# Input and output DMAs split over two queues, the last h group normalised on the Vector engine, nested conditionals in the expert loops, and a new order of attention and gate matmuls with more clock-keeping matmuls

A Trainium2 kernel in raw Bass, reviewed for correctness before it was run.

## The reference

~~~python
import numpy as np
import jax
import jax.numpy as jnp
def _softmax(x, axis=-1):
    return jax.nn.softmax(x, axis=axis)
def _gelu(x):
    return jax.nn.gelu(x, approximate=True)
def _silu(x):
    return jax.nn.silu(x)
def _sigmoid(x):
    return jax.nn.sigmoid(x)
def _layernorm(x, axis=-1, eps=1e-05):
    m = jnp.mean(x, axis=axis, keepdims=True)
    v = jnp.var(x, axis=axis, keepdims=True)
    return (x - m) / jnp.sqrt(v + eps)
def _scatter_add(tgt, idx, src, axis=0):
    return tgt.at[idx].add(src)
def _segment_sum(src, seg, n):
    return jax.ops.segment_sum(src, seg, n)
kernel_name = 'mk_sandwich_d1_jaxref_r8_24f7d8'
def setup_inputs(seed: int=0):
    np.random.seed(seed)
    _w = jnp.asarray
    def _L0_attn_setup():
        import jax, jax.numpy as jnp
        import numpy as np
        DILATION_RATE = 4
        SEGMENT_SIZE = 64
        key = jax.random.key(seed)
        x = jax.random.normal(key, (4, 1024, 128), dtype=jnp.float32)
        return {'x': x}
    _L0_attn_in = _L0_attn_setup()
    def _L0_ffn_setup():
        import math
        import jax, jax.numpy as jnp
        import numpy as np
        B, T, D, H, E, K, S = (4, 512, 128, 256, 16, 2, 2)
        ROUTE_SCALE = 1.0
        def _swiglu(x, w1, w3, w2):
            return jax.nn.silu(x @ w1) * (x @ w3) @ w2
        key = jax.random.key(seed)
        ks = jax.random.split(key, 9)
        s = 0.02
        return {'x': jax.random.normal(ks[0], (B, T, D), jnp.float32), 'gate_w': jax.random.normal(ks[1], (D, E), jnp.float32) * s, 'gate_b': jnp.zeros((E,), jnp.float32), 'ew1': jax.random.normal(ks[2], (E, D, H), jnp.float32) * s, 'ew3': jax.random.normal(ks[3], (E, D, H), jnp.float32) * s, 'ew2': jax.random.normal(ks[4], (E, H, D), jnp.float32) * s, 'sw1': jax.random.normal(ks[5], (S, D, H), jnp.float32) * s, 'sw3': jax.random.normal(ks[6], (S, D, H), jnp.float32) * s, 'sw2': jax.random.normal(ks[7], (S, H, D), jnp.float32) * s}
    _L0_ffn_in = _L0_ffn_setup()
    _d = {'L0_attn_x': _L0_attn_in['x'], 'L0_ffn_gate_w': _L0_ffn_in['gate_w'], 'L0_ffn_gate_b': _L0_ffn_in['gate_b'], 'L0_ffn_ew1': _L0_ffn_in['ew1'], 'L0_ffn_ew3': _L0_ffn_in['ew3'], 'L0_ffn_ew2': _L0_ffn_in['ew2'], 'L0_ffn_sw1': _L0_ffn_in['sw1'], 'L0_ffn_sw3': _L0_ffn_in['sw3'], 'L0_ffn_sw2': _L0_ffn_in['sw2']}
    _x0 = _d['L0_attn_x']
    _d['L0_attn_x'] = jax.random.normal(jax.random.fold_in(jax.random.key(seed), 1), (4, 512, 128), dtype=_x0.dtype)
    del _x0
    return _d
def reference(L0_attn_x, L0_ffn_gate_w, L0_ffn_gate_b, L0_ffn_ew1, L0_ffn_ew3, L0_ffn_ew2, L0_ffn_sw1, L0_ffn_sw3, L0_ffn_sw2):
    def _L0_attn_ref(x):
        import jax, jax.numpy as jnp
        import numpy as np
        DILATION_RATE = 4
        SEGMENT_SIZE = 64
        r, seg = (DILATION_RATE, SEGMENT_SIZE)
        B, S, D = x.shape
        n = S // r
        g = n // seg
        scale = 1.0 / jnp.sqrt(jnp.asarray(D, dtype=x.dtype))
        xs = x.reshape(B, g, seg, r, D)
        scores = jnp.einsum('bgqrd,bgkrd->brgqk', xs, xs) * scale
        probs = jax.nn.softmax(scores, axis=-1)
        out = jnp.einsum('brgqk,bgkrd->bgqrd', probs, xs)
        return out.reshape(B, S, D) / r
    def _L0_ffn_ref(x, gate_w, gate_b, ew1, ew3, ew2, sw1, sw3, sw2):
        import math
        import jax, jax.numpy as jnp
        import numpy as np
        B, T, D, H, E, K, S = (4, 512, 128, 256, 16, 2, 2)
        ROUTE_SCALE = 1.0
        def _swiglu(x, w1, w3, w2):
            return jax.nn.silu(x @ w1) * (x @ w3) @ w2
        Bx, Tx, Dx = x.shape
        flat = x.reshape(-1, Dx)
        N = flat.shape[0]
        n_experts = gate_w.shape[1]
        logits = flat @ gate_w
        scores = jax.nn.softmax(logits.astype(jnp.float32), -1) + gate_b
        _, topi = jax.lax.top_k(scores, K)
        weights = jnp.take_along_axis(logits, topi, axis=-1) * ROUTE_SCALE
        weights = weights.astype(flat.dtype)
        capacity = math.ceil(N * K / n_experts * 1.25)
        def per_expert(gid, w1, w3, w2):
            match = topi == gid
            assigned = match.any(-1)
            w_tok = jnp.sum(jnp.where(match, weights, 0.0), -1)
            wm = jnp.where(assigned, w_tok, -jnp.inf)
            vals, idx = jax.lax.top_k(wm, capacity)
            valid = assigned[idx]
            xs = flat[idx]
            y = _swiglu(xs, w1, w3, w2) * jnp.where(valid, vals, 0.0)[:, None]
            return (idx, y)
        idxs, ys = jax.vmap(per_expert)(jnp.arange(n_experts), ew1, ew3, ew2)
        out = jnp.zeros_like(flat).at[idxs.reshape(-1)].add(ys.reshape(-1, Dx))
        shared = jax.vmap(lambda w1, w3, w2: _swiglu(flat, w1, w3, w2))(sw1, sw3, sw2)
        out = out + shared.mean(0)
        return out.reshape(Bx, Tx, Dx)
    x = L0_attn_x
    x = x + _layernorm(_L0_attn_ref(_layernorm(x, axis=-1)), axis=-1)
    x = x + _layernorm(_L0_ffn_ref(_layernorm(x, axis=-1), L0_ffn_gate_w, L0_ffn_gate_b, L0_ffn_ew1, L0_ffn_ew3, L0_ffn_ew2, L0_ffn_sw1, L0_ffn_sw3, L0_ffn_sw2), axis=-1)
    return x
_drawn_inputs = setup_inputs
def setup_inputs(seed=0):
    import zlib
    import numpy as np
    out = dict(_drawn_inputs(seed))
    spreads = {'L0_ffn_gate_b': (0.0, 0.1)}
    factors = {}
    for name, (base, spread) in spreads.items():
        noise = np.random.default_rng([zlib.crc32(name.encode()), seed]).standard_normal(out[name].shape)
        drawn = base * np.exp(spread * noise) if base else spread * noise
        out[name] = jnp.asarray(drawn.astype(out[name].dtype))
    for name, factor in factors.items():
        out[name] = (out[name] * factor).astype(out[name].dtype)
    return out
~~~

## The kernel before

This version passed the check below.

Parts that the change does not touch are left out, as marked.

~~~python
from contextlib import ExitStack
import concourse.bass as bass
import numpy as np
from concourse import mybir
B, T, D, E, H, S = 4, 512, 128, 16, 256, 2
N = B * T
NT = N // 128
CAP = 320
CH = 8
CW = N // CH
HB = H // 128
SLOT_ROWS = (128, 128, 64)
HW = 132
EPS = 1e-5
UNASSIGNED = -1.0e38
ROUNDS = 8
SU = S * HB
ZEROED = 64
AHEAD = 4
BY_SCALAR = 2
START = 4
C_ID, C_BLOCK, C_BEFORE, C_DELTA = 0, 128, 256, 384
C_IOTA = 512
C_CAND = C_IOTA + 384
C_STEP = C_CAND + 3 * (2 * ROUNDS + 1)
C_EIX = C_STEP + 2 * ROUNDS
C_PLACE = C_EIX + E
C_SPREAD = C_PLACE + 1
C_SLOT = C_SPREAD + E
C_GBASE = C_SLOT + 3
C_CBASE = C_GBASE + 1
C_PAD = C_CBASE + 1
C_ALL = C_PAD + HW
# ... lines 34 to 55 left out
def build(nc, x, gate_w, gate_b, ew1, ew3, ew2, sw1, sw3, sw2, consts, out):
    f32, bf16, f16, i32 = mybir.dt.float32, mybir.dt.bfloat16, mybir.dt.float16, mybir.dt.int32
    ALU, ACT, AX = mybir.AluOpType, mybir.ActivationFunctionType, mybir.AxisListType.X
    v, s_, g_ = nc.vector, nc.scalar, nc.gpsimd
    ctx = ExitStack()
    with ctx:
        def sb(name, shape, dt=f32):
            return ctx.enter_context(nc.sbuf_tensor(name, shape, dt))
        def sem(name):
            return ctx.enter_context(nc.semaphore(name))
        htab = nc.dram_tensor("htab", [N + 1, HW], f32).ap()
        ytab = nc.dram_tensor("ytab", [2 * N, D], f32).ap()
        def tiled(ap):
            v = ap.rearrange("(a q rp r2) d -> r2 rp q a d", q=64, rp=2, r2=2)
            return [[v[r2][rp] for rp in range(2)] for r2 in range(2)]
        def tiles(buf):
            v = buf[:, :, :].rearrange("p (a rp) d -> p rp a d", rp=2)
            return [[v[64 * r2:64 * r2 + 64, rp] for rp in range(2)] for r2 in range(2)]
        def move(eng, dst, src, done):
            for r2 in range(2):
                for rp in range(2):
                    eng.dma_start(dst[r2][rp], src[r2][rp]).then_inc(done, 16)
        cst = sb("cst", [128, C_ALL])
        xs_in = sb("x_in", [128, NT, D])
        xn = sb("xn", [128, NT, D + 2])
        xnT = sb("xnT", [128, NT, 128])
        P = sb("P", [128, NT, 128])
# ... lines 83 to 124 left out
        K = sb("K", [128, CW])
# ... lines 126 to 148 left out
        R = sb("R", [128, CW + 1], f16)
# ... lines 150 to 173 left out
        total = sb("total", [128, NT, D])
        res = xs_in
        bank = [ctx.enter_context(nc.psum_tensor(f"bank{i}", [128, 512], f32)) for i in range(8)]
        P_BANK = ((0, 1, 2), (3, 5, 6))
        G_BANK, U_BANK = (1, 2), (3, 5)
        SG_BANK, SU_BANK = (0, 1), (3, 5)
        SUM_BANK = (4, 0, 7, 1)
        def group(b, last=False):
            return slice(8 * (b % 2) + b // 2, 8 * (b % 2) + 8, 2) if last else slice(4 * b, 4 * b + 4)
        def group_tiles(b, last=False):
            return range(NT)[group(b, last)]
        def attended_pair(t):
            return bank[4 + (t // 2) % 4][:, 0:2 * (D + 2)].rearrange("p (t d) -> p t d", t=2)
        def attended(t):
            return attended_pair(t)[:, t % 2, :]
        def of_slot(ap, j):
            return ap[:, bass.ds(j, 1)]
        def load_tiles(eng, buf, src, half_, done):
            a = CH // 2 * half_
            for r2 in range(2):
                for rp in range(2):
                    eng.dma_start(tiles(buf)[r2][rp][:, a:a + CH // 2], tiled(src)[r2][rp][:, a:a + CH // 2]).then_inc(done, 16)
        s_id, s_const, s_w, s_bias = sem("identity_loaded"), sem("constants_loaded"), sem("weights_loaded"), sem("bias_loaded")
        s_x = [sem("x_first_half_loaded"), sem("x_second_half_loaded")]
        s_zero, s_pad, s_hw = sem("zeros_set"), sem("pad_row_written"), sem("htab_written")
        s_half, s_set, s_cc = sem("half_set"), sem("fills_set"), sem("constants_cast")
        s_var = [sem(f"var{k}_ready") for k in range(4)]
        s_r = [sem(f"rstd{k}_ready") for k in range(4)]
        s_sh1, s_idle, s_xnv = sem("attn_shift_ready"), sem("idle_set"), sem("xn_by_vector_ready")
        s_xn, s_xt, s_xtc = sem("xn_ready"), sem("x_transposed"), sem("xT_copied")
        s_sc, s_ex, s_pv, s_x1 = sem("scores_ready"), sem("probs_ready"), sem("attn_ready"), sem("x1_ready")
        s_h, s_ht, s_htc, s_lg = sem("h_ready"), sem("h_transposed"), sem("hT_copied"), sem("logits_ready")
        s_lmx, s_gex = sem("logits_centred"), sem("gate_exp_ready")
        s_h1 = sem("choices_in_h")
        s_asg, s_nct = sem("assigned_ready"), sem("expert_counts_ready")
        s_lval, s_spread, s_list = sem("list_values_ready"), sem("list_spread"), sem("list_ready")
        s_wm, s_kt = sem("masked_logits_ready"), sem("expert_major_ready")
        s_cnt, s_tot = sem("counts_ready"), sem("totals_ready")
        s_up, s_sil, s_gu, s_w2m = sem("shared_up_done"), sem("shared_silu_done"), sem("shared_gu_done"), sem("mean_w2_ready")
        s_eq, s_eqt, s_R, s_D, s_Dc = (sem("ties_counted"), sem("tie_totals"), sem("rows_ready"), sem("differences_ready"),
                                       sem("differences_copied"))
        s_ge, s_G, s_tok = sem("slots_compared"), sem("prefix_rows_ready"), sem("tokens_of_slots")
        s_wl = [sem(f"expert_weights{k}_loaded") for k in range(AHEAD)]
        s_gat = [sem(f"rows{k}_gathered") for k in range(AHEAD)]
        s_sct = [sem("rows_scattered_even"), sem("rows_scattered_odd")]
        s_idx, s_dst = sem("index_copied"), sem("destinations_ready")
        s_gt, s_gtc = sem("gathered_transposed"), sem("gathered_T_copied")
        s_eu, s_es, s_eg, s_ed, s_yc = (sem("expert_up_done"), sem("expert_silu_done"), sem("expert_gu_done"),
                                        sem("expert_down_done"), sem("expert_out_copied"))
        s_yl = [sem("y_group0_loaded"), sem("y_group1_loaded"), sem("y_groups23_loaded")]
        s_sum = sem("result_summed")
        s_n4, s_fin, s_out = sem("result_normed"), sem("result_ready"), sem("out_written")
        s_v, s_dv = sem("vector_step"), sem("vector_end_step")
        counts_from_start = (s_sil, s_gu, s_gt, s_dst, s_yc, s_gtc, s_eg, s_ed, s_tok, s_G)
        def places(eng, n, body):
            with eng.Fori(0, E - AHEAD + 1, AHEAD) as i:
                with eng.If(i < n):
                    for k in range(AHEAD):
                        with eng.If(i + k < n):
                            body(i + k, k)
        def loaded(j, k):
            return 48 // AHEAD * (j - k) + 48
        def scattered(eng, n):
            eng.wait_ge(s_sct[0], 48 * ((n + 1) // 2) + ZEROED)
            eng.wait_ge(s_sct[1], 48 * (n // 2) + ZEROED)
        def load_results(eng, r2):
            for g in range(2):
                for c in range(2):
                    a = CH * c + 4 * g
                    eng.dma_start(tiles(y)[r2][0][:, a:a + 4], tiled(ytab[:, :])[r2][0][:, a:a + 4]).then_inc(s_yl[g], 16)
            eng.dma_start(tiles(y)[r2][1], tiled(ytab[:, :])[r2][1]).then_inc(s_yl[2], 16)
        def in_use(eng):
            return eng.value_load(elist_i[0:1, E:E + 1], min_val=2, max_val=E)
        block = ctx.enter_context(nc.Block())
        @block.sync
        def _(sp):
            for s in counts_from_start:
                sp.sem_inc(s, START)
            load_tiles(sp, xs_in, x, 0, s_x[0])
            load_tiles(sp, xs_in, x, 1, s_x[1])
            sp.dma_start(cst[:, 128:C_ALL], consts[:, 128:C_ALL]).then_inc(s_const, 16)
            sp.dma_start(gw[:], gate_w).then_inc(s_w, 16)
            sp.dma_start(w1s[:], sw1.rearrange("s d h -> d s h")).then_inc(s_w, 16)
            sp.dma_start(w3s[:], sw3.rearrange("s d h -> d s h")).then_inc(s_w, 16)
            sp.dma_start(w2s[:], sw2.rearrange("s (k p) d -> p (s k) d", p=128)).then_inc(s_w, 16)
            sp.dma_start(bias[:], gate_b.rearrange("(o e) -> o e", o=1).broadcast_to([128, E])).then_inc(s_bias, 16)
            sp.wait_ge(s_const, 16)
            sp.dma_start(htab[N:N + 1, :], cst[0:1, C_PAD:C_PAD + HW]).then_inc(s_pad, 16)
            sp.wait_ge(s_h1, 1)
            move(sp, tiled(htab[0:N, :]), tiles(h), s_hw)
            sp.wait_ge(s_list, 1)
            n = in_use(sp)
            def load_weights(j, k):
                e = sp.value_load(elist_i[0:1, bass.ds(j, 1)], min_val=0, max_val=E - 1)
                sp.wait_ge(s_ed, j + 1 - AHEAD + START)
                sp.dma_start(w1e[:, k], ew1[bass.ds(e, 1)].rearrange("o d h -> d (o h)")).then_inc(s_wl[k], 16)
                sp.dma_start(w3e[:, k], ew3[bass.ds(e, 1)].rearrange("o d h -> d (o h)")).then_inc(s_wl[k], 16)
                sp.dma_start(w2e[:, k], ew2[bass.ds(e, 1)].rearrange("o (k p) d -> p (o k) d", p=128)).then_inc(s_wl[k], 16)
            places(sp, n, load_weights)
            scattered(sp, n)
            load_results(sp, 0)
            for g in range(B):
                sp.wait_ge(s_fin, g + 1)
                t0 = group(g, True).start
                for r2 in range(2):
                    sp.dma_start(tiled(out)[r2][g // 2][:, t0 // 2:t0 // 2 + 4],
                                 tiles(res)[r2][g // 2][:, t0 // 2:t0 // 2 + 4]).then_inc(s_out, 16)
            sp.wait_ge(s_out, 128)
        @block.gpsimd
        def _(pool):
            pool.memset(half[:], -0.5).then_inc(s_half, 1)
            pool.memset(zeros[:], 0.0).then_inc(s_zero, 1)
            g_.memset(xn[:, :, D:D + 2], 1.0)
            g_.memset(P[:], 0.0).then_inc(s_set, 1)
            pool.wait_ge(s_half, 1)
            def normalise(k, b, shifted):
                q = group(b, k == 3)
                seen = (3 if k == 3 else 2) * b
                pool.wait_ge(s_var[k], b + 1)
                g_.tensor_tensor(rstd[k][:, q], var[k][:, q], half[:], ALU.pow).then_inc(s_r[k], 1)
                if shifted:
                    pool.wait_ge(s_r[k], seen + 1)
                    g_.tensor_tensor(shift[k][:, q], nmean[k][:, q], rstd[k][:, q], ALU.mult).then_inc(s_r[k], 1)
            for b in range(B):
                normalise(0, b, b < BY_SCALAR)
            for b in range(B + 1):
                if b < B:
                    normalise(1, b, False)
                if b:
                    normalise(2, b - 1, True)
            pool.wait_ge(s_r[1], B)
            g_.tensor_tensor(shift[1][:], mv[1][:, :, 0], rstd[1][:], ALU.mult).then_inc(s_sh1, 1)
            pool.wait_ge(s_const, 16)
            g_.tensor_copy(blockb[:], cst[:, C_BLOCK:C_BLOCK + 128])
# ... lines 308 to 315 left out
            with pool.Fori(0, 4) as c:
                for k in range(SU):
                    pool.wait_ge(s_sil, c * SU + k + 1 + START)
                    g_.tensor_tensor(gu[:, bass.ds(c * SU + k, 1), :].rearrange("p o n -> p (o n)"), sil[:, k % 2], upc[:, k % 2],
                                     ALU.mult).then_inc(s_gu, 1)
            pool.wait_ge(s_sct[1], ZEROED)
            pool.wait_ge(s_pad, 16)
            pool.wait_ge(s_list, 1)
            n = in_use(pool)
            last_token, last_result = pool.to_reg(N), pool.to_reg(2 * N - 1)
            def gather(j, k):
                pool.wait_ge(s_gt, j + 1 - AHEAD + START)
                pool.wait_ge(s_dst, j + 1 - AHEAD + START)
# ... lines 329 to 332 left out
                for m, rows in enumerate(SLOT_ROWS):
                    g_.indirect_dma_start(
                        out=xg[0:rows, k, m, :], out_offset=None, in_=htab[:, :],
                        in_offset=bass.IndirectOffsetOnAxis(ap=idx[0:rows, k, m:m + 1], axis=0),
                        bounds_check=last_token, oob_is_err=False).then_inc(s_gat[k], 16)
            def scatter(j, k):
                this = pool.compute_val(j + 1 + START)
                pool.wait_ge(s_sct[0], ZEROED)
                pool.wait_ge(s_dst, this)
                pool.wait_ge(s_yc, this)
                for m, rows in enumerate(SLOT_ROWS):
                    g_.indirect_dma_start(
                        out=ytab[:, :], out_offset=bass.IndirectOffsetOnAxis(ap=dst[0:rows, k, m:m + 1], axis=0),
                        in_=ye[0:rows, k % 2, m, :], in_offset=None,
                        bounds_check=last_result, oob_is_err=False).then_inc(s_sct[k % 2], 16)
            gather(0, 0), gather(1, 1)
            for k in range(2, AHEAD):
                with pool.If(n > k):
                    gather(k, k)
            with pool.Fori(0, E - AHEAD + 1, AHEAD) as i:
                with pool.If(i < n):
                    for k in range(AHEAD):
                        with pool.If(i + k < n):
                            scatter(i + k, k)
                        with pool.If(i + k + AHEAD < n):
                            gather(i + k + AHEAD, k)
            for b in range(B):
                normalise(3, b, True)
                q = group(b, True)
                pool.wait_ge(s_r[3], 3 * b + 2)
                g_.tensor_tensor(shift[3][:, q], shift[3][:, q], shift[1][:, q], ALU.subtract).then_inc(s_r[3], 1)
        @block.scalar
        def _(ac):
            ac.dma_start(cst[:, 0:128], consts[:, 0:128]).then_inc(s_id, 16)
            def norm(k, t, dst_, src):
                return s_.activation(dst_, src, ACT.Identity, bias=shift[k][:, t:t + 1], scale=rstd[k][:, t:t + 1])
            def norm_x(b):
                ac.wait_ge(s_r[0], 2 * b + 2)
                for t in range(4 * b, 4 * b + 4):
                    last = norm(0, t, xn[:, t, 0:D], xs_in[:, t, :])
                last.then_inc(s_xn, 1)
            def copy_xT(b):
                ac.wait_ge(s_xt, b + 1)
                s_.activation(xnT[:, 4 * b:4 * b + 4, :], bank[b % 2][:, :], ACT.Identity).then_inc(s_xtc, 1)
            def exponentials(b):
                ac.wait_ge(s_sc, b + 1)
                ac.wait_ge(s_set, 1)
                sc4 = bank[2 + b % 2][:, :].rearrange("p (t k) -> p t k", t=4)
                for r2 in range(2):
                    q = slice(64 * r2, 64 * r2 + 64)
                    s_.activation(P[q, 4 * b:4 * b + 4, q], sc4[q, :, q], ACT.Exp, scale=float(D) ** -0.5).then_inc(s_ex, 1)
            def norm_h(b):
                ac.wait_ge(s_r[2], 2 * b + 2)
                for t in range(4 * b, 4 * b + 4):
                    last = norm(2, t, h[:, t, 0:D], x1[:, t, :])
                last.then_inc(s_h, 1)
            def copy_hT(b):
                ac.wait_ge(s_ht, b + 1)
                s_.activation(hT[:, 512 * b:512 * b + 512], bank[b % 2][:, :], ACT.Identity).then_inc(s_htc, 1)
            norm_x(0), norm_x(1), copy_xT(0), copy_xT(1), exponentials(0), copy_xT(2), exponentials(1)
            copy_xT(3), exponentials(2), exponentials(3)
            for b in range(B):
                norm_h(b), copy_hT(b)
            ac.wait_ge(s_lmx, 1)
            s_.activation(ex[:], sc[:], ACT.Exp).then_inc(s_gex, 1)
            s_.preload_act_table(ACT.Silu)
            ac.wait_ge(s_w, 64)
            s_.activation(w2m[:], w2s[:], ACT.Identity, scale=1.0 / S).then_inc(s_w2m, 1)
            with ac.Fori(0, 4) as c:
                for k in range(SU):
                    ac.wait_ge(s_up, c * SU + k + 1)
                    ac.wait_ge(s_gu, c * SU + k - 1 + START)
                    s_.activation(sil[:, k % 2], bank[SG_BANK[k % 2]][:], ACT.Silu)
                    s_.activation(upc[:, k % 2], bank[SU_BANK[k % 2]][:], ACT.Identity).then_inc(s_sil, 1)
            n = in_use(ac)
            def copy_gathered(j, k):
                ac.wait_ge(s_gt, j + 1 + START)
                s_.activation(xgT[:, k % 2], bank[0][:, 0:CAP], ACT.Identity).then_inc(s_gtc, 1)
            def hidden(j, k):
                for hb in range(HB):
                    ac.wait_ge(s_eu, 2 * j + hb + 1)
                    s_.activation(sile[:, hb], bank[G_BANK[hb]][:, 0:CAP], ACT.Silu).then_inc(s_es, 1)
            def weigh(j, k):
                ac.wait_ge(s_ed, j + 1 + START)
                ac.wait_ge(s_sct[k % 2], 24 * (j - k % 2) + ZEROED)
                ac.wait_ge(s_dst, j + 1 + START)
                for m, rows in enumerate(SLOT_ROWS):
                    last = s_.activation(ye[0:rows, k % 2, m], bank[6][0:rows, 128 * m:128 * m + 128], ACT.Identity,
                                         scale=wslot[0:rows, k, m:m + 1])
                last.then_inc(s_yc, 1)
            copy_gathered(0, 0)
            with ac.Fori(0, E - AHEAD + 1, AHEAD) as i:
                with ac.If(i < n):
                    for k in range(AHEAD):
                        with ac.If(i + k < n):
                            hidden(i + k, k)
                        with ac.If(i + k + 1 < n):
                            copy_gathered(i + k + 1, (k + 1) % AHEAD)
                        with ac.If(i + k < n):
                            weigh(i + k, k)
            scattered(ac, n)
            load_results(ac, 1)
            for b in range(B):
                ac.wait_ge(s_r[3], 3 * b + 3)
                for i, t in enumerate(group_tiles(b, True)):
                    last = norm(3, t, total[:, t, :], bank[SUM_BANK[b]][:, 128 * i:128 * i + 128])
                last.then_inc(s_n4, 1)
        @block.vector
        def _(dv):
            done = [0]
            def link(ins):
                done[0] += 1
                ins.then_inc(s_v, 1)
                dv.wait_ge(s_v, done[0])
            ended = [0]
            def end_link(ins):
                ended[0] += 1
                ins.then_inc(s_dv, 1)
                dv.wait_ge(s_dv, ended[0])
            def stats(k, b, src):
                for i, t in enumerate(group_tiles(b, k == 3)):
                    last = v.bn_stats(bn[k][:, t, :], src(i, t))
                wait = end_link if k == 3 else link
                wait(last)
                for t in group_tiles(b, k == 3):
                    last = v.bn_aggr(mv[k][:, t, :], bn[k][:, t, :])
                wait(last)
                q = group(b, k == 3)
                if k != 1:
                    v.tensor_scalar(nmean[k][:, q], mv[k][:, q, 0], -1.0, None, ALU.mult)
                    v.tensor_scalar(var[k][:, q], mv[k][:, q, 1], EPS, None, ALU.add).then_inc(s_var[k], 1)
            def bc(ap):
                return ap[:, :].rearrange("p (t o) -> p t o", o=1).broadcast_to([128, NT, E])
# ... lines 466 to 468 left out
            for b in range(B):
                dv.wait_ge(s_x[b // 2], 64)
                stats(0, b, lambda i, t: xs_in[:, t, :])
            for b in range(BY_SCALAR, B):
                dv.wait_ge(s_r[0], BY_SCALAR + b + 1)
                for t in group_tiles(b):
                    last = v.tensor_scalar(xn[:, t, 0:D], xs_in[:, t, :], mv[0][:, t, 0:1], rstd[0][:, t:t + 1],
                                           ALU.subtract, ALU.mult)
                last.then_inc(s_xnv, 1)
            for b in range(B + 1):
                if b < B:
                    q = group(b)
                    dv.wait_ge(s_pv, b + 1)
                    for t in (4 * b, 4 * b + 2):
                        v.tensor_copy(lsum[:, t:t + 2], attended_pair(t)[:, :, D])
                    stats(1, b, lambda i, t: attended(t)[:, 0:D])
                    link(v.scalar_tensor_tensor(lsq[:, q], lsum[:, q], EPS * 16, lsum[:, q], ALU.mult, ALU.mult))
                    v.tensor_tensor(var[1][:, q], lsq[:, q], mv[1][:, q, 1], ALU.add).then_inc(s_var[1], 1)
                if b:
                    dv.wait_ge(s_r[1], b)
                    for t in group_tiles(b - 1):
                        last = v.scalar_tensor_tensor(x1[:, t, :], attended(t)[:, 0:D], rstd[1][:, t:t + 1], xs_in[:, t, :],
                                                      ALU.mult, ALU.add)
                    last.then_inc(s_x1, 1)
                    dv.wait_ge(s_x1, b)
                    stats(2, b - 1, lambda i, t: x1[:, t, :])
            logits = bank[2][:, 0:256].rearrange("p (t e) -> p t e", e=E)
            dv.wait_ge(s_lg, 1)
            link(v.tensor_reduce(mx[:], logits, AX, ALU.max))
            v.tensor_tensor(sc[:], logits, bc(mx), ALU.subtract).then_inc(s_lmx, 1)
            v.tensor_copy(lg[:], logits)
            dv.wait_ge(s_gex, 1)
            link(v.tensor_reduce(mx[:], ex[:], AX, ALU.add))
            link(v.reciprocal(inv[:], mx[:]))
            link(v.tensor_tensor(sc[:], ex[:], bc(inv), ALU.mult))
            dv.wait_ge(s_bias, 16)
            link(v.tensor_tensor(sc[:], sc[:], be(bias[:]), ALU.add))
# ... lines 506 to 539 left out
            per_round, between = 4, 6
            def search(half_, key, i, k):
                nth = half_ * ROUNDS + i * 4 + k
                steps = start + nth * per_round + half_ * between
# ... lines 544 to 554 left out
                v.scalar_tensor_tensor(cand[:], dec[:, 0:1].broadcast_to([128, 3]), cst[:, bass.ds(C_STEP + nth, 1)],
                                       nextc[:], ALU.mult, ALU.add).then_inc(s_v, 1)
                v.scalar_tensor_tensor(base[:], dec[:], cst[:, bass.ds(C_STEP + nth, 1)], base[:],
                                       ALU.mult, ALU.add).then_inc(s_v, 1)
                dv.wait_ge(s_v, steps + 3)
            with dv.Fori(0, 2) as i:
# ... lines 561 to 566 left out
            link(v.scalar_tensor_tensor(at_place[:], rank[:], cst[:, C_PLACE:C_PLACE + 1], used[:], ALU.is_equal, ALU.mult,
                                        accum_out=lval[:, 0:1]))
            v.tensor_scalar(lspread[:], cst[:, C_SPREAD:C_SPREAD + E], lval[:, 0:1], None, ALU.mult).then_inc(s_lval, 1)
            link(v.tensor_copy(lo[:], part[:, 1]))
            link(v.scalar_tensor_tensor(key2[:], hi[:], base[:, 0:1], lo[:], ALU.subtract, ALU.add))
# ... lines 572 to 584 left out
            done[0] += ROUNDS * per_round
            dv.wait_ge(s_v, done[0])
            v.tensor_scalar(above[:], key2[:], base[:, 0:1], None, ALU.is_gt, ALU.add, accum_out=tot[:, 0:1])
            v.scalar_tensor_tensor(ties[:], key2[:], base[:, 0:1], assigned[:], ALU.is_equal, ALU.mult,
# ... lines 589 to 626 left out
            steps = done[0]
            def expert(j, k):
                dv.wait_ge(s_gat[k], loaded(j, k))
                v.tensor_scalar(ne1[:, k], xg[:, k, :, D], of_slot(elist, j), None, ALU.not_equal)
                v.tensor_tensor(wdiff[:, k], xg[:, k, :, D + 2], xg[:, k, :, D + 1], ALU.subtract).then_inc(s_v, 3)
                dv.wait_ge(s_v, steps + 6 * j + 3)
                v.tensor_tensor(wdiff[:, k], wdiff[:, k], ne1[:, k], ALU.mult).then_inc(s_v, 3)
                dv.wait_ge(s_v, steps + 6 * j + 6)
                dv.wait_ge(s_yc, j + 1 - AHEAD + START)
# ... lines 636 to 638 left out
                v.scalar_tensor_tensor(dst[:, k], ne1[:, k], float(N), tokf[:, bass.ds(3 * j, 3)],
                                       ALU.mult, ALU.add).then_inc(s_dst, 1)
                for hb in range(HB):
                    dv.wait_ge(s_es, 2 * j + hb + 1)
                    v.tensor_tensor(gue[:, hb], sile[:, hb], bank[U_BANK[hb]][:, 0:CAP], ALU.mult).then_inc(s_eg, 1)
            places(dv, n, expert)
            for b in range(B + 1):
# ... lines 646 to 648 left out
                if b:
                    q = group(b - 1, True)
                    dv.wait_ge(s_n4, b)
                    v.tensor_tensor(res[:, q, :], total[:, q, :], x1[:, q, :], ALU.add).then_inc(s_fin, 1)
        @block.tensor
        def _(pe):
            t_ = nc.tensor
            def keep_clock(bank_, times):
                for _i in range(times):
                    t_.matmul(bank[bank_][:], idle[:, 0:128], idle[:], start=True, stop=True)
            def transpose_x(b):
                pe.wait_ge(s_xn, b + 1) if b < BY_SCALAR else pe.wait_ge(s_xnv, b + 1 - BY_SCALAR)
                if b == 0:
                    pe.wait_ge(s_id, 16)
                else:
                    pe.wait_ge(s_xtc, max(b - 1, 1)) if b >= 2 else None
                for t in range(4):
                    last = t_.transpose(bank[b % 2][:, 128 * t:128 * t + 128], xn[:, 4 * b + t, 0:D], ident)
                last.then_inc(s_xt, 1)
            def scores(b):
                pe.wait_ge(s_xtc, b + 1)
                if b >= 2:
                    pe.wait_ge(s_ex, 2 * (b - 1))
                for t in range(4):
                    xt = xnT[:, 4 * b + t, :]
                    last = t_.matmul(bank[2 + b % 2][:, 128 * t:128 * t + 128], xt, xt, start=True, stop=True)
                last.then_inc(s_sc, 1)
            def attend(b):
                pe.wait_ge(s_ex, 2 * (b + 1))
                if b >= 2:
                    pe.wait_ge(s_x1, b - 1)
                for t in range(4 * b, 4 * b + 4):
                    last = t_.matmul(attended(t), P[:, t, :], xn[:, t, :], start=True, stop=True)
                last.then_inc(s_pv, 1)
            def transpose_h(b):
                pe.wait_ge(s_h, b + 1)
                pe.wait_ge(s_htc, b - 1) if b >= 2 else pe.wait_ge(s_xtc, b + 3)
                for t in range(4):
                    last = t_.transpose(bank[b % 2][:, 128 * t:128 * t + 128], h[:, 4 * b + t, 0:D], ident)
                last.then_inc(s_ht, 1)
            def gate(b):
                pe.wait_ge(s_htc, b + 1)
                for t in range(4 * b, 4 * b + 4):
                    last = t_.matmul(bank[2][:, E * t:E * t + E], hT[:, 128 * t:128 * t + 128], gw[:],
                                     start=True, stop=True)
                return last
            pe.wait_ge(s_idle, 1)
            with pe.Fori(0, 8):
                keep_clock(7, 4)
            transpose_x(0), transpose_x(1), scores(0), transpose_x(2), scores(1)
            attend(0), transpose_x(3), scores(2), attend(1), scores(3), attend(2), attend(3)
            pe.wait_ge(s_w, 64)
            transpose_h(0), transpose_h(1), gate(0), transpose_h(2), gate(1), transpose_h(3), gate(2)
            gate(3).then_inc(s_lg, 1)
            def up(c, k):
                sh, hb = k // HB, k % HB
                xt = hT[:, bass.ds(c * 512, 512)]
                pe.wait_ge(s_sil, c * SU + k - 1 + START)
                t_.matmul(bank[SG_BANK[k % 2]][:], w1s[:, sh, 128 * hb:128 * hb + 128], xt, start=True, stop=True)
                t_.matmul(bank[SU_BANK[k % 2]][:], w3s[:, sh, 128 * hb:128 * hb + 128], xt,
                          start=True, stop=True).then_inc(s_up, 1)
            def totals(nth):
                pe.wait_ge(s_cnt, nth + 1)
                t_.matmul(bank[6][:, 0:3], blockb[:], cnt[:], start=True, stop=True).then_inc(s_tot, 1)
            def down(g, i):
                t = group_tiles(g, True)[i]
                for k in range(SU):
                    t_.matmul(bank[SUM_BANK[g]][:, 128 * i:128 * i + 128],
# ... lines 717 to 735 left out
            pe.wait_ge(s_lval, 1)
            t_.matmul(bank[6][:, 272:272 + E], onesb[:], lspread[:], start=True, stop=True).then_inc(s_spread, 1)
            rounds(2)
            pe.wait_ge(s_gu, 2 * SU + START)
# ... lines 740 to 745 left out
            pe.wait_ge(s_eq, 1)
            t_.matmul(bank[6][:, 0:2], block_, tot[:], start=True, stop=True)
            t_.matmul(bank[6][:, 2:4], beforef, tot[:], start=True, stop=True).then_inc(s_eqt, 1)
            down(2, 1), down(2, 2)
            n = in_use(pe)
            pe.wait_ge(s_sil, 4 * SU + START)
            pe.wait_ge(s_R, 1)
            t_.matmul(bank[5][:, 0:CW + 1], deltah[:], R[:], start=True, stop=True).then_inc(s_D, 1)
            down(2, 3)
            pe.wait_ge(s_Dc, 1)
            def prefixes(j, k):
                pe.wait_ge(s_ge, j + 1)
                pe.wait_ge(s_tok, j - 1 + START)
                keep_clock(P_BANK[k % 2][0], 2)
                for m in range(3):
                    last = t_.matmul(bank[P_BANK[k % 2][m]][:, 0:CW + 1], ge[:, k % 2, 128 * m:128 * m + 128], Dl[:],
                                     start=True, stop=True)
                last.then_inc(s_G, 1)
            places(pe, n, prefixes)
            def transpose_gathered(j, k):
                pe.wait_ge(s_gat[k], loaded(j, k))
                pe.wait_ge(s_gtc, j + START)
                for m, rows in enumerate(SLOT_ROWS):
                    last = t_.transpose(bank[0][:, 128 * m:128 * m + rows], xg[0:rows, k, m, 0:D],
                                        ident[0:rows, 0:rows])
                last.then_inc(s_gt, 1)
            def expert_up(j, k):
                pe.wait_ge(s_wl[k], loaded(j, k))
                pe.wait_ge(s_gtc, j + 1 + START)
                pe.wait_ge(s_eg, 2 * j + START)
                for hb in range(HB):
                    t_.matmul(bank[G_BANK[hb]][:, 0:CAP], w1e[:, k, 128 * hb:128 * hb + 128], xgT[:, k % 2], start=True, stop=True)
                    t_.matmul(bank[U_BANK[hb]][:, 0:CAP], w3e[:, k, 128 * hb:128 * hb + 128], xgT[:, k % 2],
                              start=True, stop=True).then_inc(s_eu, 1)
            def expert_down(j, k):
                pe.wait_ge(s_yc, j + START)
                for hb in range(HB):
                    pe.wait_ge(s_eg, 2 * j + hb + 1 + START)
                    for m in (0, 2, 1):
                        rows = SLOT_ROWS[m]
                        last = t_.matmul(bank[6][0:rows, 128 * m:128 * m + 128], gue[:, hb, 128 * m:128 * m + rows],
                                         w2e[:, k, hb, :], start=m == 0 and hb == 0, stop=m == 1 and hb == HB - 1)
                last.then_inc(s_ed, 1)
            pe.wait_ge(s_tok, n + START)
            transpose_gathered(0, 0)
            with pe.Fori(0, E - AHEAD + 1, AHEAD) as i:
                with pe.If(i < n):
                    for k in range(AHEAD):
                        with pe.If(i + k < n):
                            expert_up(i + k, k)
                        with pe.If(i + k + 1 < n):
                            transpose_gathered(i + k + 1, (k + 1) % AHEAD)
                        with pe.If(i + k < n):
                            expert_down(i + k, k)
            pe.wait_ge(s_gu, 4 * SU + START)
            pe.wait_ge(s_eg, 2 * n + START)
            for g in (1, 3):
                for i in range(4):
                    down(g, i)
            keep_clock(2, 16)
            for g in range(B):
                pe.wait_ge(s_yl[min(g, 2)], (64, 64, 32, 32)[g])
                for i, t in enumerate(group_tiles(g, True)):
                    for c in range(2):
                        last = t_.matmul(bank[SUM_BANK[g]][:, 128 * i:128 * i + 128], ident, y[:, c * NT + t, :],
                                         start=False, stop=i == 3 and c == 1)
                last.then_inc(s_sum, 1)
_INS = ["L0_attn_x", "L0_ffn_gate_w", "L0_ffn_gate_b", "L0_ffn_ew1", "L0_ffn_ew3", "L0_ffn_ew2",
        "L0_ffn_sw1", "L0_ffn_sw3", "L0_ffn_sw2"]
def kernel(**inputs):
    import numpy as _np
    import concourse.bacc as _bacc
    from concourse import mybir as _mybir
    from concourse.bass_utils import run_bass_kernel_spmd as _run
    nc = _bacc.Bacc("TRN2", target_bir_lowering=False, num_devices=1)
    arrays, args = {}, []
    for name in _INS:
# ... lines 823 to 826 left out
        args.append(nc.dram_tensor(f"in_{name}", a.shape, _mybir.dt.from_np(a.dtype), kind="ExternalInput").ap())
    arrays["in_constants"] = constants()
    args.append(nc.dram_tensor("in_constants", (128, C_ALL), _mybir.dt.float32, kind="ExternalInput").ap())
    args.append(nc.dram_tensor("out_0", (N, D), _mybir.dt.float32, kind="ExternalOutput").ap())
# ... lines 831 to 834 left out
~~~

## The change

The change shortens the serial stretches at both ends of a fused attention and mixture-of-experts kernel. The input load and the last output store are shared between the SP and ACT queues, and the expert results arrive with one semaphore per output group. The Vector engine normalises the last quarter of `h`, so ScalarE only has to copy its transpose. Expert loops nest their conditionals so that a finished engine skips the remaining tests, and filler matmuls into idle PSUM banks keep the PE clock high while it waits.

~~~diff
--- before.py
+++ after.py
@@ -187,20 +187,21 @@
         def attended(t):
             return attended_pair(t)[:, t % 2, :]
         def of_slot(ap, j):
             return ap[:, bass.ds(j, 1)]
-        def load_tiles(eng, buf, src, half_, done):
-            a = CH // 2 * half_
-            for r2 in range(2):
+        def load_x(eng, r2):
+            for half_ in range(2):
+                a = CH // 2 * half_
                 for rp in range(2):
-                    eng.dma_start(tiles(buf)[r2][rp][:, a:a + CH // 2], tiled(src)[r2][rp][:, a:a + CH // 2]).then_inc(done, 16)
+                    eng.dma_start(tiles(xs_in)[r2][rp][:, a:a + CH // 2], tiled(x)[r2][rp][:, a:a + CH // 2]).then_inc(s_x[half_], 16)
         s_id, s_const, s_w, s_bias = sem("identity_loaded"), sem("constants_loaded"), sem("weights_loaded"), sem("bias_loaded")
         s_x = [sem("x_first_half_loaded"), sem("x_second_half_loaded")]
         s_zero, s_pad, s_hw = sem("zeros_set"), sem("pad_row_written"), sem("htab_written")
         s_half, s_set, s_cc = sem("half_set"), sem("fills_set"), sem("constants_cast")
         s_var = [sem(f"var{k}_ready") for k in range(4)]
         s_r = [sem(f"rstd{k}_ready") for k in range(4)]
         s_sh1, s_idle, s_xnv = sem("attn_shift_ready"), sem("idle_set"), sem("xn_by_vector_ready")
+        s_hv = sem("last_h_ready")
         s_xn, s_xt, s_xtc = sem("xn_ready"), sem("x_transposed"), sem("xT_copied")
         s_sc, s_ex, s_pv, s_x1 = sem("scores_ready"), sem("probs_ready"), sem("attn_ready"), sem("x1_ready")
         s_h, s_ht, s_htc, s_lg = sem("h_ready"), sem("h_transposed"), sem("hT_copied"), sem("logits_ready")
         s_lmx, s_gex = sem("logits_centred"), sem("gate_exp_ready")
@@ -219,39 +220,43 @@
         s_idx, s_dst = sem("index_copied"), sem("destinations_ready")
         s_gt, s_gtc = sem("gathered_transposed"), sem("gathered_T_copied")
         s_eu, s_es, s_eg, s_ed, s_yc = (sem("expert_up_done"), sem("expert_silu_done"), sem("expert_gu_done"),
                                         sem("expert_down_done"), sem("expert_out_copied"))
-        s_yl = [sem("y_group0_loaded"), sem("y_group1_loaded"), sem("y_groups23_loaded")]
+        s_yl = [sem(f"y_group{g}_loaded") for g in range(B)]
         s_sum = sem("result_summed")
         s_n4, s_fin, s_out = sem("result_normed"), sem("result_ready"), sem("out_written")
         s_v, s_dv = sem("vector_step"), sem("vector_end_step")
         counts_from_start = (s_sil, s_gu, s_gt, s_dst, s_yc, s_gtc, s_eg, s_ed, s_tok, s_G)
         def places(eng, n, body):
+            def from_(i, k):
+                with eng.If(i + k < n):
+                    body(i + k, k)
+                    if k + 1 < AHEAD:
+                        from_(i, k + 1)
             with eng.Fori(0, E - AHEAD + 1, AHEAD) as i:
-                with eng.If(i < n):
-                    for k in range(AHEAD):
-                        with eng.If(i + k < n):
-                            body(i + k, k)
+                from_(i, 0)
         def loaded(j, k):
             return 48 // AHEAD * (j - k) + 48
         def scattered(eng, n):
             eng.wait_ge(s_sct[0], 48 * ((n + 1) // 2) + ZEROED)
             eng.wait_ge(s_sct[1], 48 * (n // 2) + ZEROED)
         def load_results(eng, r2):
-            for g in range(2):
+            for g in range(B):
                 for c in range(2):
-                    a = CH * c + 4 * g
-                    eng.dma_start(tiles(y)[r2][0][:, a:a + 4], tiled(ytab[:, :])[r2][0][:, a:a + 4]).then_inc(s_yl[g], 16)
-            eng.dma_start(tiles(y)[r2][1], tiled(ytab[:, :])[r2][1]).then_inc(s_yl[2], 16)
+                    a = CH * c + 4 * (g % 2)
+                    eng.dma_start(tiles(y)[r2][g // 2][:, a:a + 4], tiled(ytab[:, :])[r2][g // 2][:, a:a + 4]).then_inc(s_yl[g], 16)
+        def store(eng, g, r2):
+            eng.wait_ge(s_fin, g + 1)
+            a = group(g, True).start // 2
+            eng.dma_start(tiled(out)[r2][g // 2][:, a:a + 4], tiles(res)[r2][g // 2][:, a:a + 4]).then_inc(s_out, 16)
         def in_use(eng):
             return eng.value_load(elist_i[0:1, E:E + 1], min_val=2, max_val=E)
         block = ctx.enter_context(nc.Block())
         @block.sync
         def _(sp):
+            load_x(sp, 0)
             for s in counts_from_start:
                 sp.sem_inc(s, START)
-            load_tiles(sp, xs_in, x, 0, s_x[0])
-            load_tiles(sp, xs_in, x, 1, s_x[1])
             sp.dma_start(cst[:, 128:C_ALL], consts[:, 128:C_ALL]).then_inc(s_const, 16)
             sp.dma_start(gw[:], gate_w).then_inc(s_w, 16)
             sp.dma_start(w1s[:], sw1.rearrange("s d h -> d s h")).then_inc(s_w, 16)
             sp.dma_start(w3s[:], sw3.rearrange("s d h -> d s h")).then_inc(s_w, 16)
@@ -271,14 +276,11 @@
                 sp.dma_start(w2e[:, k], ew2[bass.ds(e, 1)].rearrange("o (k p) d -> p (o k) d", p=128)).then_inc(s_wl[k], 16)
             places(sp, n, load_weights)
             scattered(sp, n)
             load_results(sp, 0)
-            for g in range(B):
-                sp.wait_ge(s_fin, g + 1)
-                t0 = group(g, True).start
-                for r2 in range(2):
-                    sp.dma_start(tiled(out)[r2][g // 2][:, t0 // 2:t0 // 2 + 4],
-                                 tiles(res)[r2][g // 2][:, t0 // 2:t0 // 2 + 4]).then_inc(s_out, 16)
+            for g in range(B - 1):
+                store(sp, g, 0), store(sp, g, 1)
+            store(sp, B - 1, 0)
             sp.wait_ge(s_out, 128)
         @block.gpsimd
         def _(pool):
             pool.memset(half[:], -0.5).then_inc(s_half, 1)
@@ -348,22 +350,21 @@
             gather(0, 0), gather(1, 1)
             for k in range(2, AHEAD):
                 with pool.If(n > k):
                     gather(k, k)
-            with pool.Fori(0, E - AHEAD + 1, AHEAD) as i:
-                with pool.If(i < n):
-                    for k in range(AHEAD):
-                        with pool.If(i + k < n):
-                            scatter(i + k, k)
-                        with pool.If(i + k + AHEAD < n):
-                            gather(i + k + AHEAD, k)
+            def scatter_and_gather(j, k):
+                scatter(j, k)
+                with pool.If(j + AHEAD < n):
+                    gather(j + AHEAD, k)
+            places(pool, n, scatter_and_gather)
             for b in range(B):
                 normalise(3, b, True)
                 q = group(b, True)
                 pool.wait_ge(s_r[3], 3 * b + 2)
                 g_.tensor_tensor(shift[3][:, q], shift[3][:, q], shift[1][:, q], ALU.subtract).then_inc(s_r[3], 1)
         @block.scalar
         def _(ac):
+            load_x(ac, 1)
             ac.dma_start(cst[:, 0:128], consts[:, 0:128]).then_inc(s_id, 16)
             def norm(k, t, dst_, src):
                 return s_.activation(dst_, src, ACT.Identity, bias=shift[k][:, t:t + 1], scale=rstd[k][:, t:t + 1])
             def norm_x(b):
@@ -390,10 +391,11 @@
                 ac.wait_ge(s_ht, b + 1)
                 s_.activation(hT[:, 512 * b:512 * b + 512], bank[b % 2][:, :], ACT.Identity).then_inc(s_htc, 1)
             norm_x(0), norm_x(1), copy_xT(0), copy_xT(1), exponentials(0), copy_xT(2), exponentials(1)
             copy_xT(3), exponentials(2), exponentials(3)
-            for b in range(B):
+            for b in range(B - 1):
                 norm_h(b), copy_hT(b)
+            copy_hT(B - 1)
             ac.wait_ge(s_lmx, 1)
             s_.activation(ex[:], sc[:], ACT.Exp).then_inc(s_gex, 1)
             s_.preload_act_table(ACT.Silu)
             ac.wait_ge(s_w, 64)
@@ -420,24 +422,22 @@
                     last = s_.activation(ye[0:rows, k % 2, m], bank[6][0:rows, 128 * m:128 * m + 128], ACT.Identity,
                                          scale=wslot[0:rows, k, m:m + 1])
                 last.then_inc(s_yc, 1)
             copy_gathered(0, 0)
-            with ac.Fori(0, E - AHEAD + 1, AHEAD) as i:
-                with ac.If(i < n):
-                    for k in range(AHEAD):
-                        with ac.If(i + k < n):
-                            hidden(i + k, k)
-                        with ac.If(i + k + 1 < n):
-                            copy_gathered(i + k + 1, (k + 1) % AHEAD)
-                        with ac.If(i + k < n):
-                            weigh(i + k, k)
+            def expert(j, k):
+                hidden(j, k)
+                with ac.If(j + 1 < n):
+                    copy_gathered(j + 1, (k + 1) % AHEAD)
+                weigh(j, k)
+            places(ac, n, expert)
             scattered(ac, n)
             load_results(ac, 1)
             for b in range(B):
                 ac.wait_ge(s_r[3], 3 * b + 3)
                 for i, t in enumerate(group_tiles(b, True)):
                     last = norm(3, t, total[:, t, :], bank[SUM_BANK[b]][:, 128 * i:128 * i + 128])
                 last.then_inc(s_n4, 1)
+            store(ac, B - 1, 1)
         @block.vector
         def _(dv):
             done = [0]
             def link(ins):
@@ -491,10 +491,15 @@
                                                       ALU.mult, ALU.add)
                     last.then_inc(s_x1, 1)
                     dv.wait_ge(s_x1, b)
                     stats(2, b - 1, lambda i, t: x1[:, t, :])
+            dv.wait_ge(s_r[2], 2 * B - 1)
+            for t in group_tiles(B - 1):
+                last = v.tensor_scalar(h[:, t, 0:D], x1[:, t, :], mv[2][:, t, 0:1], rstd[2][:, t:t + 1],
+                                       ALU.subtract, ALU.mult)
+            last.then_inc(s_hv, 1)
             logits = bank[2][:, 0:256].rearrange("p (t e) -> p t e", e=E)
-            dv.wait_ge(s_lg, 1)
+            dv.wait_ge(s_lg, B)
             link(v.tensor_reduce(mx[:], logits, AX, ALU.max))
             v.tensor_tensor(sc[:], logits, bc(mx), ALU.subtract).then_inc(s_lmx, 1)
             v.tensor_copy(lg[:], logits)
             dv.wait_ge(s_gex, 1)
@@ -680,9 +685,9 @@
                 for t in range(4 * b, 4 * b + 4):
                     last = t_.matmul(attended(t), P[:, t, :], xn[:, t, :], start=True, stop=True)
                 last.then_inc(s_pv, 1)
             def transpose_h(b):
-                pe.wait_ge(s_h, b + 1)
+                pe.wait_ge(s_h, b + 1) if b < B - 1 else pe.wait_ge(s_hv, 1)
                 pe.wait_ge(s_htc, b - 1) if b >= 2 else pe.wait_ge(s_xtc, b + 3)
                 for t in range(4):
                     last = t_.transpose(bank[b % 2][:, 128 * t:128 * t + 128], h[:, 4 * b + t, 0:D], ident)
                 last.then_inc(s_ht, 1)
@@ -690,17 +695,26 @@
                 pe.wait_ge(s_htc, b + 1)
                 for t in range(4 * b, 4 * b + 4):
                     last = t_.matmul(bank[2][:, E * t:E * t + E], hT[:, 128 * t:128 * t + 128], gw[:],
                                      start=True, stop=True)
-                return last
+                last.then_inc(s_lg, 1)
             pe.wait_ge(s_idle, 1)
-            with pe.Fori(0, 8):
+            with pe.Fori(0, 7):
                 keep_clock(7, 4)
-            transpose_x(0), transpose_x(1), scores(0), transpose_x(2), scores(1)
-            attend(0), transpose_x(3), scores(2), attend(1), scores(3), attend(2), attend(3)
+            transpose_x(0), transpose_x(1), scores(0), transpose_x(2), attend(0), scores(1)
+            transpose_x(3), scores(2), attend(1), scores(3)
+            keep_clock(0, 8)
+            attend(2)
+            keep_clock(0, 12)
+            attend(3)
+            keep_clock(3, 4)
             pe.wait_ge(s_w, 64)
-            transpose_h(0), transpose_h(1), gate(0), transpose_h(2), gate(1), transpose_h(3), gate(2)
-            gate(3).then_inc(s_lg, 1)
+            for b in range(B):
+                transpose_h(b)
+                keep_clock(3, 6 if b < B - 1 else 2)
+                gate(b)
+                if b < B - 1:
+                    keep_clock(3, 6)
             def up(c, k):
                 sh, hb = k // HB, k % HB
                 xt = hT[:, bass.ds(c * 512, 512)]
                 pe.wait_ge(s_sil, c * SU + k - 1 + START)
@@ -755,9 +769,9 @@
             pe.wait_ge(s_Dc, 1)
             def prefixes(j, k):
                 pe.wait_ge(s_ge, j + 1)
                 pe.wait_ge(s_tok, j - 1 + START)
-                keep_clock(P_BANK[k % 2][0], 2)
+                keep_clock(P_BANK[k % 2][0], 4)
                 for m in range(3):
                     last = t_.matmul(bank[P_BANK[k % 2][m]][:, 0:CW + 1], ge[:, k % 2, 128 * m:128 * m + 128], Dl[:],
                                      start=True, stop=True)
                 last.then_inc(s_G, 1)
@@ -787,25 +801,22 @@
                                          w2e[:, k, hb, :], start=m == 0 and hb == 0, stop=m == 1 and hb == HB - 1)
                 last.then_inc(s_ed, 1)
             pe.wait_ge(s_tok, n + START)
             transpose_gathered(0, 0)
-            with pe.Fori(0, E - AHEAD + 1, AHEAD) as i:
-                with pe.If(i < n):
-                    for k in range(AHEAD):
-                        with pe.If(i + k < n):
-                            expert_up(i + k, k)
-                        with pe.If(i + k + 1 < n):
-                            transpose_gathered(i + k + 1, (k + 1) % AHEAD)
-                        with pe.If(i + k < n):
-                            expert_down(i + k, k)
+            def expert(j, k):
+                expert_up(j, k)
+                with pe.If(j + 1 < n):
+                    transpose_gathered(j + 1, (k + 1) % AHEAD)
+                expert_down(j, k)
+            places(pe, n, expert)
             pe.wait_ge(s_gu, 4 * SU + START)
             pe.wait_ge(s_eg, 2 * n + START)
             for g in (1, 3):
                 for i in range(4):
                     down(g, i)
-            keep_clock(2, 16)
+            keep_clock(2, 14)
             for g in range(B):
-                pe.wait_ge(s_yl[min(g, 2)], (64, 64, 32, 32)[g])
+                pe.wait_ge(s_yl[g], 64)
                 for i, t in enumerate(group_tiles(g, True)):
                     for c in range(2):
                         last = t_.matmul(bank[SUM_BANK[g]][:, 128 * i:128 * i + 128], ident, y[:, c * NT + t, :],
                                          start=False, stop=i == 3 and c == 1)
~~~

## The check

The check is the build for the chip, then a run in the instruction-level simulator with its race detector on. The run must end, and the outputs must be finite and agree with the reference within bounds. The ways it can end:

A. it passes
B. a data race: two accesses to the same memory (SBUF, PSUM or DRAM) that nothing orders, a PSUM bank conflict among them
C. a semaphore race: a wait that different increments can meet, or an increment or clear that is not ordered with a wait and can change what the wait sees
D. deadlock or hang: instructions wait on each other for ever, whether the build finds the cycle, the simulator stops, or the run times out
E. NaN or inf turns up in an output or on the way
F. wrong values: finite, but they differ from the reference by more than the check allows
G. a read of memory that was never written or still holds another tile's data, or an access out of bounds
H. the build refuses the kernel: no space, an operand or instruction that the hardware rules do not allow, or a check of the builder such as low-precision accumulation
I. the chip stops the program with an error

## The review, before the run

**Filler matmuls and PSUM banks (highest risk).** `keep_clock` overwrites a whole bank, so each target must have no pending reader.
- `keep_clock(0, 8)` and `keep_clock(0, 12)`: bank 0 last held `transpose_x(2)`, read by `copy_xT(2)`. `scores(2)` waits `s_xtc >= 3` and `scores(3)` waits for 4, both earlier on PE. The next user, `transpose_h(0)`, is also PE.
- `keep_clock(3, 4)` follows `attend(3)`, which waits `s_ex >= 8`. That covers both halves of `exponentials(3)`, the last reader of bank 3. The fillers between `transpose_h` and `gate` also use bank 3, which nobody reads until `up` refills it. Logits are in bank 2 and `h` transposes in banks 0 and 1.
- In `prefixes` only the filler count changes. The wait `s_tok >= j - 1 + START` still precedes it, and sum banks 4 and 7 are not in `P_BANK`.

**New PE order.** `attend(0)` now precedes `scores(1)`. It needs `s_ex >= 2`. ACT reaches `exponentials(0)` after `copy_xT(0)` and `copy_xT(1)`, which need only `transpose_x(0)`, `transpose_x(1)` and `scores(0)`, all issued earlier. `attend(2)` needs `s_x1 >= 1`. Vector gets there after `s_pv >= 2`, and `attend(1)` is earlier on PE. There is no cycle.

**Last `h` group on Vector.** `normalise(2, b, True)` adds two to `s_r[2]` per group, so the rstd of group 3 brings it to 7, which is `2 * B - 1`. `mv[2]` was waited for through `link`, and `x1` through `dv.wait_ge(s_x1, b)`. PE takes `s_hv >= 1` for `b == 3`. ACT increments `s_h` three times and PE waits for at most 3. `copy_hT(3)` still waits `s_ht >= 4`.

The SP read of `h` for `htab` follows `s_h1`, which Vector raises after `s_lg >= 4`. That chain passes through the `s_hv` consumer, so the new `h` writes are ordered too. Vector finishes reading banks 6 and 7 before `s_hv`, so their reuse by PE stays ordered. Formula `(x - mean) * rstd` matches the existing `xn` code, and both pointer scalars match that code.

**`s_lg`.** Each `gate` adds one, four in all, and Vector waits for `B`. ScalarE's and SP's streams are fully visible and neither waits on it; nor does GpSimd in the lines shown.

**Input load.** Each `s_x[half_]` gets two DMAs from SP and two from ACT, 64 in all, and Vector waits for 64. The partition halves are disjoint. The `START` increments now follow four DMA issues, still far ahead of their first use.

**Result load.** For group `g`, `a = CH * c + 4 * (g % 2)` in plane `g // 2`. Group 2 gives tiles 1,3,5,7 and group 3 gives 9,11,13,15, as `group_tiles(g, True)` says. Two values of `c` times two of `r2` give 64 per semaphore, matching `pe.wait_ge(s_yl[g], 64)`.

**Output store.** SP issues seven stores and ACT one: 8 × 16 = 128, SP's final wait. Starts `0, 8, 1, 9` halve to 0, 4, 0, 4 in the right planes. ACT's `s_fin >= 4` depends on the `s_n4` it has just raised, so nothing blocks.

**Nested `places`.** `i + k + 1 < n` implies `i + k < n`, so nesting runs the same bodies in the same order. ACT keeps hidden, next copy, weigh. PE keeps up, next transpose, down. Pool's gather of `j + AHEAD` implies `j < n`. Fori trips are 0, 4, 8, 12 and `j` stays at most 15.

**Least trust.** The deeper conditionals reach four levels, five with the inner test, and could raise register pressure at build. An unseen wait for `s_h >= 4` in an omitted line would hang. The ordering through `s_lg` makes such a wait unnecessary. Numerics move only by rounding in one group; a flip in expert selection is improbable.

Chances: A 86%, B 4%, C 2%, D 3%, E 0.5%, F 1.5%, G 0.5%, H 2%, I 0.5%.

Forecast: A

## The result

The version passed the check.

## Which parts matter

Each of these was run through the same check:

- the change without its part at lines 495 to 702 (from `logits = bank[2][:, 0:256].rearrange("p (t e) -> p t e", e=E)`) of the kernel before: deadlocked ("DeadlockException: Deadlock detected! / simulate(): machine quiescent with 15 timeline(s) still parked — deadlock: /   core 0 I-1097: parked on SemWait { wait: SyncWait { sync_type: semaphore, id: 134, ant_name: Some("logits_ready"), wait_mode: sem_ge_imm, wait_value: Some(1), wait_reg: None }, receive_overhead_ns: 7 }")

## Why

The part that the partial run bears on is the move of `h` group 3 from ScalarE to Vector. It spans three streams. ScalarE now runs `norm_h` for `range(B - 1)`, so `s_h` ends at 3. Vector writes the group and ends it with `last.then_inc(s_hv, 1)`. PE chooses its wait with `pe.wait_ge(s_h, b + 1) if b < B - 1 else pe.wait_ge(s_hv, 1)`, so `transpose_h` never asks `s_h` for 4.

The run with the part at lines 495 to 702 put back to its old form shows the cost of a mismatch. ScalarE kept its shorter loop, while the Vector, `transpose_h`, gate and PE-order edits were undone.

PE's order is then `transpose_h(3)` before `gate(3).then_inc(s_lg, 1)`, and Vector stands at `dv.wait_ge(s_lg, 1)`. `transpose_h(3)` waits for `s_h` at 4, but ScalarE raises it only to 3 and then waits in `copy_hT(3)` for `s_ht` at 4. The three completed transposes leave `s_ht` at 3. PE therefore never reaches `gate(3)`, and Vector waits for ever. The tool's message agrees: a park on `logits_ready` with `wait_value: Some(1)`.

That run reverts several edits together. The shown code explains it by the `s_h` count, but no run isolates the new PE order or the filler matmuls.

The Vector write reads the right scale because of `dv.wait_ge(s_r[2], 2 * B - 1)`. GpSimd adds two per group: one for `rstd`, then one for `shift` after a wait. The shift of group 3 itself waits for 7. So 7 needs all four `rstd` steps and the first three shifts, and no other set of increments can reach it. A wait of 6 would have let Vector read `rstd` before group 3 was written (not run).

Each `gate(b)` now adds one to `s_lg`, and Vector waits for `B`. Keeping the old wait of 1 beside four increments would let Vector read bank 2 after the first gate, while PE still fills it (not run).

Fillers overwrite a whole bank. `keep_clock(0, 8)` follows `scores(3)`, whose wait for `s_xtc` at 4 covers `copy_xT(2)`, the last reader of bank 0 before the filler. `keep_clock(3, 4)` follows `attend(3)`, whose wait for `s_ex` at 8 covers both halves of `exponentials(3)`. A bank 3 filler placed between `scores(3)` and that wait could have destroyed scores before they were read (not run).

The attention order has no cycle. `attend(2)` waits for `s_x1` at 1, which Vector raises after `s_pv` reaches 2. `attend(0)` and `attend(1)` are both earlier on PE.

The DMA counts close. Each `s_x` gets four DMAs, 64. Each `s_yl[g]` gets two values of `c` from each of two queues, 64. `s_out` gets seven stores from SP and one from ScalarE, 128. ScalarE's wait for `s_fin` at 4 comes in program order after the instruction that makes its own last `s_n4` increment.

In the nested `places`, `j + 1 < n` implies `j < n`, so the same bodies run in the same order.

The evidence does not settle which of the other parts would fail alone, nor what the lines left out do with these semaphores beyond the pass of the whole.

## On a chip

The pass leaves open whether the changed filler counts keep PE's clock up on a chip: the Trainium skill's TensorE page says the activity window is free-running and the number of cold matmuls varies from run to run. Numerically, `h` group 3 now comes from Vector's subtract-then-multiply instead of ScalarE's scale and bias, and nothing shown compares the two roundings on a chip.

## The review in hindsight

The forecast was right. The deciding step was the count "ACT increments `s_h` three times and PE waits for at most 3", matched with `s_hv` for the last group; that is the balance the partial run breaks. The review also named a wait for `s_h` at 4 as what would hang, which is the form the partial run took, though on the shown line in `transpose_h` and not on an omitted one.

Two reasons were thinner than the conclusions they carried. The `START` increments were called safe because they are "far ahead of their first use", which is an argument from time. The sounder reason is that the shown waits demand totals that include `START`, so a late increment only delays them. For `s_r[2]`, the review gave the value 7 without saying why no other increments can add up to it; GpSimd's wait before each shift closes that. Neither changed the outcome.

## What to carry to other kernels

When one slice of a loop's work moves to another engine, recount every semaphore the old producer raised and every wait on it: the shorter producer loop, the new semaphore and the consumer's special case must change together. In the partial run, three increments met a wait for four, and the deadlock message, as far as it is shown, named a different semaphore further down the chain. So trace a parked wait back through its producers to the first count that cannot be reached.
